# A change to a kernel

A Trainium2 kernel in raw Bass. Each change is traced through the code before it is run; then its result is given, and at the end why.

## The inputs

The reference program's inputs, by name, type and shape:

~~~text
x: float32 [1, 128, 256]
ctx_768: float32 [1, 12544, 192]
L0_xattn_Wq: float32 [256, 256]
L0_xattn_bq: float32 [256]
L0_xattn_Wk: float32 [192, 256]
L0_xattn_bk: float32 [256]
L0_xattn_Wv: float32 [192, 256]
L0_xattn_bv: float32 [256]
L0_xattn_W1: float32 [256, 512]
L0_xattn_b1: float32 [512]
L0_xattn_W2: float32 [512, 256]
L0_xattn_b2: float32 [256]
L0_attn_c_attn_w: float32 [256, 768]
L0_attn_c_attn_b: float32 [768]
L0_attn_c_proj_w: float32 [256, 256]
L0_attn_c_proj_b: float32 [256]
L0_ffn_Wg: float32 [256, 8]
L0_ffn_bg: float32 [8]
L0_ffn_W1: float32 [8, 256, 1024]
L0_ffn_b1: float32 [8, 1024]
L0_ffn_W2: float32 [8, 1024, 256]
L0_ffn_b2: float32 [8, 256]
L1_xattn_Wq: float32 [256, 1024]
L1_xattn_Wk: float32 [192, 1024]
L1_xattn_Wv: float32 [192, 1024]
L1_xattn_Wo: float32 [1024, 256]
L1_xattn_bo: float32 [256]
L1_attn_W: float32 [256, 256]
L1_ffn_router_kernel_DE: float32 [256, 8]
L1_ffn_kernel_gating_EDF: float32 [8, 256, 512]
L1_ffn_kernel_up_EDF: float32 [8, 256, 512]
L1_ffn_kernel_down_EFD: float32 [8, 512, 256]
~~~

## The kernel

This version passes the check below. Parts that the changes do not touch are left out, as marked.

~~~python
from contextlib import ExitStack
import numpy as np
import concourse.bass as bass
from concourse import mybir
F32 = mybir.dt.float32
F16 = mybir.dt.float16
ALU = mybir.AluOpType
ACT = mybir.ActivationFunctionType
AX = mybir.AxisListType
P = 128
EPS = 1e-5
H = 16
# ... lines 13 to 15 left out
class Settle:
    def __init__(self, engine, sem):
        self.engine, self.sem, self.n = engine, sem, 0
    def __call__(self, ins):
        self.n += 1
        ins.then_inc(self.sem, 1)
        self.engine.wait_ge(self.sem, self.n)
# ... lines 23 to 26 left out
def perceiver_kernel(nc, d, out):
    _, N_TOK, D = d["x"].shape
    _, M, C = d["ctx_768"].shape
# ... lines 30 to 32 left out
    assert N_TOK == P and D == 2 * P and C == 192 and M % P == 0
    NT = M // P
    CH = 7
# ... lines 36 to 44 left out
    with ExitStack() as ctx:
        def sb(name, shape, dt):
            return ctx.enter_context(nc.sbuf_tensor(name, shape, dt))
        def sem(name):
            return ctx.enter_context(nc.semaphore(name))
# ... lines 50 to 62 left out
        bias2 = tail[0:8, 0:D]
        wg = tail[:, 256:272].rearrange("p (a n) -> p a n", a=2)
        bias_rows = tail[0:8, 272:272 + D]
        wv16 = sb("wv16", [P, 4, 1024], F16)
        v16 = sb("v16", [P, 2 * 8 * 130], F16)
        cp = wv16[:, 0:2, :].rearrange("p a n -> p (a n)").bitcast(F32).rearrange("p (k n) -> p k n", k=4)
        W = sb("W", [P, 15680], F32)
        ctx32 = [W[:, 1536 + n * CW:1536 + (n + 1) * CW] for n in range(3)]
        x = sb("x_tok", [P, D], F32)
        xn = sb("xn", [P, D], F32)
# ... lines 73 to 83 left out
        ps = ctx.enter_context(nc.psum_tensor("ps", [P, 8, 512], F32))
# ... lines 85 to 87 left out
        quarter, ones32 = small[:, 48:50], small[:, 64:96]
        def dram(name, shape, dt=F16):
            return nc.dram_tensor(name, shape, dt, kind="Internal").ap()
        ld_x, ld_bias, ld_w, ld_w2, st_out = (sem(n) for n in ("ld_x", "ld_bias", "ld_w", "ld_w2", "st_out"))
        ld_exp0 = [sem(f"ld_exp0_{e}") for e in range(NE)]
        ld_exp1 = [sem(f"ld_exp1_{e}") for e in range(NE)]
        ld_ctx = [sem(f"ld_ctx{n}") for n in range(3)]
        ld_cp = sem("ld_cp")
        ld_keys = [sem(f"ld_keys{n}") for n in range(2)]
        ld_wv, ld_wk0 = sem("ld_wv"), sem("ld_wk0")
        st_val, ld_val = ([sem(f"{name}{n}") for n in range(2)] for name in ("st_val", "ld_val"))
        st_hi, st_low = ([sem(f"st_{part}{n}") for n in range(3)] for part in ("hi", "low"))
        POOL_SPLITS = 4
        COLS_IN, TAIL_IN, GATE_IN = 6 * 16, 13 * 16, 15 * 16
        EARLY = 40
        PROJ_IN = (16, 4 * 16)
        WV_IN = (2 * 16, 4 * 16)
        REST_IN = (3 * 16, 4 * 16)
        dve_own, pool_own = sem("dve_own"), sem("pool_own")
        bk_made = sem("bk_made")
        constants, rows_blank, keys_const = sem("constants"), sem("rows_blank"), sem("keys_const")
        col_blank, ident16_made, cols_turned, cols_made = (
            sem(n) for n in ("col_blank", "ident16_made", "cols_turned", "cols_made"))
        ctx_hi_cast, ctx_split = sem("ctx_hi_cast"), sem("ctx_split")
        ab_turned, lo_turned = sem("ab_turned"), sem("lo_turned")
        hi_out, b_out, lo_out = (sem(n) for n in ("hi_out", "b_out", "lo_out"))
        ln_var, ln_rstd, ln_xn, ln_turned, ln_made = (
            sem(n) for n in ("ln_var", "ln_rstd", "ln_xn", "ln_turned", "ln_made"))
        q_projected, q_hi, q_low, q_placed = (sem(n) for n in ("q_projected", "q_hi", "q_low", "q_placed"))
        wk_scaled, wk_made, wv_made = sem("wk_scaled"), sem("wk_made"), sem("wv_made")
        max_scored, max_reduced, max_copied, max_merged, maxima_made, shift_made, shift_turned, rows_made = (
            sem(n) for n in ("max_scored", "max_reduced", "max_copied", "max_merged", "maxima_made", "shift_made",
                             "shift_turned", "rows_made"))
        keys_summed, keys_hi, keys_low = (sem(n) for n in ("keys_summed", "keys_hi", "keys_low"))
        values_summed, values_hi, values_hi_act, values_made = (
            sem(n) for n in ("values_summed", "values_hi", "values_hi_act", "values_made"))
        values0_summed, values0_out = sem("values0_summed"), sem("values0_out")
        sums_read = sem("sums_read")
        scored, exped, low_made, weighed, att_made = (
            sem(n) for n in ("scored", "exped", "low_made", "weighed", "att_made"))
        wo_turned, wo_in, att_parts = sem("wo_turned"), sem("wo_in"), sem("att_parts")
        low_placed = sem("low_placed")
        outT_made, outT_turned = sem("outT_made"), sem("outT_turned")
# ... lines 131 to 136 stand in the diff
        hid_summed, hid_made, hid_act, exp_summed, exp_added = (
            sem(n) for n in ("hid_summed", "hid_made", "hid_act", "exp_summed", "exp_added"))
        CL, row = {}, 0
        for name, n in (("L0_xattn_bq", 2), ("L0_xattn_bk", 2), ("L0_xattn_bv", 2), ("L0_xattn_b1", 4),
                        ("L0_attn_c_attn_b", 4), ("L0_ffn_b1", NE * F0 // P)):
            CL[name] = row
            row += n
        BR = {name: n for n, name in enumerate(("L0_xattn_b2", "L0_attn_c_attn_b", "L0_attn_c_proj_b",
                                                "L1_xattn_bo", "L0_ffn_bg"))}
        def col(name, i):
            return cols[:, CL[name] + i:CL[name] + i + 1]
        def row_select(name):
            return ident[0:8, BR[name]:BR[name] + 1].to_broadcast([8, P])
        class XA:
            pass
        L0, L1 = XA(), XA()
        L0.n, L0.dh, L0.hp, L0.inner = 0, 16, 8, 256
        L0.wq, L0.wk, L0.wv = W[:, 0:512], W[:, 512:1024], W[:, 1024:1536]
        L0.wk16 = wv16[:, :, 256:512]
        L0.wv_low = wv16[:, 3, 0:256], wv16[:, 3, 512:768]
        L0.running = W[:, 5568:9152].bitcast(F16).rearrange("p (h k) -> p h k", h=H // 2)
        L0.k_parts = [W[:, 9152 + 448 * n:9152 + 448 * (n + 1)].bitcast(F16) for n in range(6)]
        L0.copied = [p16_flat[:, n * CLEN:(n + 1) * CLEN] for n in range(3)]
        L0.dram = dram("keys0_hi", (256, M)), dram("keys0_low", (256, M))
        L0.apart, L0.shift_rows = 4, slice(96, 128)
        L1.n, L1.dh, L1.hp, L1.inner = 1, 64, 2, 1024
        L1.wq, L1.wk = stage[:, 0:2048], stage[:, 2048:4096]
        L1.wv, L1.wo = stage[:, 0:2048], stage[:, 2048:4096]
        L1.wv_low = wv16[:, 3, :], q_max[:, 0:1024]
        L1.wk16 = spare.rearrange("p (a n) -> p a n", a=4)
# ... lines 167 to 171 left out
        L1.apart, L1.shift_rows = 1, slice(64, 96)
# ... lines 173 to 297 left out
        values_dram = dram("values0", (NCH, P, VROW), F32)
        O0_BANK, T0_BANK = 6, 7
        KW1 = [[W[:, o:o + 3584].bitcast(F16).rearrange("p (h k) -> p h k", h=8) for o in (7168 * n, 7168 * n + 3584)]
               for n in range(2)]
        O1_BANK = 5
        def s_bank(i):
            return ps[:, i % 3, :]
        def v_bank(i):
            return ps[:, 3 + i % 2, 0:L1.gw]
        def n_scored1(g, t, j):
            return 2 * NT + (g * NT + t) * 2 + j + 1
        def out_cols(h):
            o = (h % L1.per_bank) * L1.vw
            return ps[:, O1_BANK + h // L1.per_bank, o:o + L1.vw]
        def p_split(part, b, j):
            o = (2 * part + b) * 1024 + j * 512
            return p16_flat[:, o:o + 512]
        E0_STAGE = stage[:, 0:2048], stage[:, 2048:4096]
        E0_VALUES = W[:, 11200:13248], W[:, 13248:15296]
        E0_KEYS = W[:, 0:2048], W[:, 2048:4096]
        E0_PROBS = W[:, 4096:6144], p16_flat.bitcast(F32)
        EXPERT0 = 2 * (E0_STAGE, E0_VALUES, E0_KEYS, E0_PROBS)
        halves = [t[:, n * (M // 2):(n + 1) * (M // 2)].bitcast(F32) for n in range(2) for t in (ctxT_a_hi, ctxT_a_lo, ctxT_b)]
        EXPERT1 = [r[:, 0:3072] for r in halves] + [W[:, 0:3072], W[:, 3072:6144]]
        wa, wr = by_rows(W[:, 14336:14848], 2, D), by_rows(W[:, 14848:14864], 2, NE)
        sa_attT = scratch[:, 0:2 * P].rearrange("p (a q) -> p a q", a=2)
        ff_hT = scratch[:, 256:256 + 4 * P].rearrange("p (a q) -> p a q", a=4)
        q_half = scratch[:, 0:512].rearrange("p (j a q) -> p j a q", j=2, a=2)
        kT = scratch[:, 512:768].rearrange("p (a q) -> p a q", a=2)
        sa_prob = scratch[:, 768:768 + 2048].rearrange("p (s q) -> p s q", s=H)
# ... lines 328 to 335 stand in the diff
        prob, mask = scratch[:, 0:128], scratch[:, 128:256]
        probT, va_rows = scratch[:, 256:384], scratch[0:1, 384:768]
# ... lines 338 to 347 stand in the diff
                sp.dma_start(by_rows(region, a, n), src.rearrange("(a p) n -> p a n", p=P)).then_inc(s, 16)
            def load_split(s, region, src):
                n = src.shape[1]
                sp.dma_start(region[:, 0:n], src[0:P, :]).then_inc(s, 16)
                sp.dma_start(region[0:CB, n:2 * n], src[P:C, :]).then_inc(s, 16)
            ctx_dram = d["ctx_768"][0].rearrange("(p t) c -> p (t c)", p=P)
            def load_chunk(c):
                if c >= 3:
                    sp.wait_ge(ctx_hi_cast, c - 2)
                    sp.wait_ge(ctx_split, c - 2)
                sp.dma_start(ctx32[c % 3], ctx_dram[:, c * CW:(c + 1) * CW]).then_inc(ld_ctx[c % 3], 16)
            def store_keys(L, b):
                c, i = L.blocks[b]
                n = L.k0 + b
                rows, ks = slice(i * P, (i + 1) * P), slice(c * CLEN, (c + 1) * CLEN)
                sp.wait_ge(keys_hi, n + 1)
                sp.dma_start(L.dram[0][rows, ks], k_part(L, b, 0)).then_inc(st_hi[n % 3], 16)
                sp.wait_ge(keys_low, n + 1)
                sp.dma_start(L.dram[1][rows, ks], k_part(L, b, 1)).then_inc(st_low[n % 3], 16)
            def wait_stores(L, c, g=0):
                for n, value in enumerate(part_stores(L, c, g)):
                    sp.wait_ge(st_hi[n], value)
                    sp.wait_ge(st_low[n], value)
            def load_keys0(c):
                wait_stores(L0, c)
                if c >= 2:
                    sp.wait_ge(scored, 2 * (c - 1) * CH)
                for r, part in enumerate((0, 1, 0)):
                    src = L0.dram[part][:, c * CLEN:(c + 1) * CLEN].rearrange("(s p) k -> p s k", p=32)
                    sp.dma_start(KW0[c % 2][32 * r:32 * (r + 1), :, :], src).then_inc(ld_keys[c % 2], 16)
            def store_values(c):
                for u, own in enumerate((slice(0, 4 * VT0), slice(4 * VT0, VROW))):
                    sp.wait_ge(values0_out, 4 * c + 2 * u + 2)
                    sp.dma_start(values_dram[c, :, own], v_out[:, own]).then_inc(st_val[u], 16)
# ... lines 382 to 387 left out
            def load_keys1(n):
# ... lines 389 to 395 left out
                ks, rows = slice(c * CLEN, (c + 1) * CLEN), slice(g * 512, (g + 1) * 512)
# ... lines 397 to 412 left out
            sp.dma_start(col_in[b1:b1 + NE * NF, :],
                         d["L0_ffn_b1"].rearrange("e (r n) -> (e r) n", n=P)).then_inc(ld_bias, 16)
            load_chunk(1)
            load_split(ld_wv, L0.wv, d["L0_xattn_Wv"])
            load_chunk(2)
            for c in range(NCH):
                if c + 3 < NCH:
                    load_chunk(c + 3)
                for i in range(L0.nI):
                    store_keys(L0, c * L0.nI + i)
                if c:
                    store_values(c - 1)
                if c in (4, 5):
                    load_values0(c - 4)
            sp.wait_ge(ctx_split, NCH)
            sp.wait_ge(lo_turned, NCH)
            load_keys0(0)
            load_keys0(1)
            sp.wait_ge(tail_blank, 1)
            for name, lo, w in (("L0_xattn_b2", 0, D), ("L0_attn_c_attn_b", 2 * D, D), ("L0_attn_c_proj_b", 0, D),
                                ("L1_xattn_bo", 0, D), ("L0_ffn_bg", 0, NE)):
                sp.dma_start(bias_rows[BR[name]:BR[name] + 1, 0:w],
                             d[name].rearrange("(a n) -> a n", a=1)[:, lo:lo + w]).then_inc(ld_bias, 16)
            load_blocks(ld_bias, tail[:, 256:272], d["L0_ffn_Wg"])
            sp.dma_start(bias2, d["L0_ffn_b2"]).then_inc(ld_bias, 16)
            store_values(NCH - 1)
            sp.wait_ge(maxima_made, 1)
            wait_stores(L0, NCH - 1)
            load_blocks(ld_w2, W[:, W1_OFF:], d["L0_xattn_W1"])
# ... lines 442 to 450 stand in the diff
            for c in range(2, NCH):
                load_keys0(c)
                load_values0(c)
            sp.wait_ge(scored, 2 * NT)
            load_expert0(0)
            load_expert0(2)
            sp.wait_ge(weighed, NT)
            load_expert0(1)
            load_expert0(3)
            for e in range(4):
                sp.wait_ge(exp_summed, e + 1)
                load_expert0(e + 4)
            sp.wait_ge(exp_summed, 5)
            load_blocks(ld_w, L1.wq, d["L1_xattn_Wq"])
            load_split(ld_w, L1.wk, d["L1_xattn_Wk"])
            sp.wait_ge(q_projected, 3)
            sp.wait_ge(wk_made, 2)
            load_split(ld_wv, L1.wv, d["L1_xattn_Wv"])
            load_blocks(ld_w2, L1.wo, d["L1_xattn_Wo"])
            def load_part1(e, n):
                name = ("L1_ffn_kernel_gating_EDF", "L1_ffn_kernel_up_EDF", "L1_ffn_kernel_down_EFD")[n]
                load_blocks(ld_exp1[e], EXPERT1[e][:, 1024 * n:1024 * (n + 1)], d[name][e])
            def load_expert1(e):
                for n in range(3):
                    load_part1(e, n)
            for b in range(L1.nB):
                store_keys(L1, b)
                if 0 <= b - EARLY < 24:
                    if b == EARLY:
# ... lines 480 to 504 left out
        def gpsimd(pool):
# ... lines 506 to 510 left out
            def split_weights16(w, dst, n, low=None):
                top, rest = w[:, 0:n], w[0:CB, n:2 * n]
                settle(pool.tensor_scalar(top, top, VS, None, ALU.mult))
                settle(pool.tensor_copy(dst[:, 0, :], top))
                settle(pool.tensor_tensor(dst[:, 1, :], top, dst[:, 0, :], ALU.subtract))
                settle(pool.tensor_scalar(rest, rest, VS, None, ALU.mult))
# ... lines 517 to 547 left out
            pool.tensor_scalar(bk_scaled, cols[:, bk:bk + 2], VS, None, ALU.mult).then_inc(bk_made, 1)
            pool.wait_ge(bk_made, 1)
            for g in range(2):
                pool.wait_ge(q_hi, g + 1)
                pool.tensor_tensor(q_two[:, g * 1024:(g + 1) * 1024].rearrange("p (h q) -> p h q", h=8),
                                   bc(q_rest[:, g, :], 1, [P, 8, P]), bc(head16[:, :], 2, [P, 8, P]),
                                   ALU.mult).then_inc(q_low, 1)
                pool.wait_ge(q_low, g + 1)
            hi, low, stack = (t.rearrange("p (g s n) -> p g s n", g=2, s=4) for t in (q_max, q_two, q_one))
            for i in range(4):
                rows = slice(32 * i, 32 * (i + 1))
# ... lines 559 to 582 left out
            pool.memset(bias_rows, 0.0).then_inc(tail_blank, 1)
# ... lines 584 to 589 left out
            pool.wait_ge(step_pe, PE_B2)
# ... lines 591 to 601 left out
            for j in range(2):
                rows = slice(64 * j, 64 * (j + 1))
# ... lines 604 to 626 left out
        def tensor(pe):
            def mm(out_, lhsT, rhs, start, stop, **kw):
                return pe.matmul(out_, lhsT, rhs, start=start, stop=stop, **kw)
            def turn_xn(k, bank):
                pe.wait_ge(ln_xn, k + 1)
                pe.transpose(ps[:, bank, 0:P], xn[:, 0:P], ident[:, :])
                pe.transpose(ps[:, bank, P:2 * P], xn[:, P:2 * P], ident[:, :]).then_inc(ln_turned, 1)
# ... lines 634 to 643 left out
            def turn_ab(c, slot):
# ... lines 645 to 649 left out
                for t in range(CH):
                    s = slice(t * P, (t + 1) * P)
# ... lines 652 to 660 left out
            def project_keys(L, b, slot):
                c, i = L.blocks[b]
                ws = slice(i * P, (i + 1) * P)
# ... lines 664 to 669 left out
                for n, (k0, k1) in enumerate(banks):
                    ks = slice(c * CLEN + k0, c * CLEN + k1)
# ... lines 672 to 676 left out
                for n, (k0, k1) in enumerate(banks):
                    rows = slice(n * CB, (n + 1) * CB)
# ... lines 679 to 681 left out
            def value_products(o, k, wv_low, vs):
                ks = slice(k * P, (k + 1) * P)
# ... lines 684 to 688 left out
            def values0(c, u, slot):
                pe.wait_ge(wv_made, 1)
                a, b = VPARTS[u]
                for t in range(a, b):
                    k = c * CH + t
                    ins = value_products(ps[:, 2 * slot, (t - a) * L0.gw:(t - a + 1) * L0.gw], k, L0.wv_low,
                                         slice(0, L0.gw))
                ins.then_inc(values0_summed, 1)
            def score_pair(L, c, h, slots):
                b = L.place[c, h // L.hp]
                pe.wait_ge(keys_hi, L.k0 + b + 1)
                for n in range(MAXB):
                    for j in range(2):
                        rows, hj = slice(64 * j, 64 * (j + 1)), h + j * L.apart
# ... lines 703 to 736 left out
            def score0(t, j):
                n, c = 2 * t + j, t // CH
                bank = n % 3 * 2
# ... lines 740 to 743 left out
                own = slice(t % CH * P, (t % CH + 1) * P)
                for i in range(4):
                    s = 4 * j + i
                    ins = mm(ps[:, bank + i // 2, i % 2 * 256:(i % 2 + 1) * 256], KW0[c % 2][:, s, own],
                             q_one[:, s * 256:(s + 1) * 256], True, True)
                ins.then_inc(scored, 1)
            def weigh0(t):
# ... lines 751 to 754 left out
                for k in range(4):
                    for i in range(4):
                        h = 4 * k + i
                        v0 = t % CH * VT0 + h * VW0
                        ins = mm(ps[32 * i:32 * (i + 1), O0_BANK, k * P:(k + 1) * P], v_in[c % 2][:, v0:v0 + 32],
# ... lines 760 to 779 left out
            def score1(g, t, j):
# ... lines 781 to 787 left out
                own = slice(t % CH * P, (t % CH + 1) * P)
                both, hi = KW1[n % 2]
                for k in range(4):
                    hh = 4 * j + k
                    qs = slice((8 * g + hh) * P, (8 * g + hh + 1) * P)
                    o = s_bank(i)[:, k * P:(k + 1) * P]
                    mm(o, both[:, hh, own], q_one[:, qs], True, False)
                    ins = mm(o, hi[:, hh, own], q_two[:, qs], False, True)
                ins.then_inc(scored, 1)
            def weigh1(g, t):
# ... lines 798 to 806 left out
                for h in range(8):
# ... lines 808 to 810 left out
                    hh = slice(h % 4 * P, (h % 4 + 1) * P)
# ... lines 812 to 815 left out
            def attend1():
# ... lines 817 to 820 left out
                for g in range(2):
                    for t in range(NT + 1):
                        if t < NT:
# ... lines 824 to 835 left out
                            value_products(v_bank(i), t, L1.wv_low, slice(g * L1.gw, (g + 1) * L1.gw)).then_inc(values_summed, 1)
# ... lines 837 to 860 left out
            ins.then_inc(step_pe, 1)
# ... lines 862 to 864 left out
            pe.wait_ge(step_dve, D_AT)
            w1, w2 = wview(W1_OFF, 2, 512), wview(W2_OFF, 4, D)
# ... lines 867 to 869 left out
            ins.then_inc(step_pe, 1)
            mm(ps[:, 2, 0:D], row_select("L0_xattn_b2"), bias_rows, True, False)
            add_causal(1)
            pe.wait_ge(step_dve, D_HID)
            for f in range(4):
                ins = mm(ps[:, 2, 0:D], ff_hT[:, f, :], w2[:, f, :], False, f == 3)
            ins.then_inc(step_pe, 1)
            add_causal(2)
            add_causal(3)
            turn_xn(1, 0)
            ca = wview(CA_OFF, 2, 3 * D)
            mm(ps[:, 2, 0:D], row_select("L0_attn_c_attn_b"), bias_rows, True, False)
            pe.wait_ge(ln_made, 2)
            for bank, first in ((1, 0), (3, 2)):
                for n in range(2):
                    w = slice((first + n) * P, (first + n + 1) * P)
                    for a in range(2):
                        ins = mm(ps[:, bank, n * P:(n + 1) * P], ca[:, a, w], xnT[:, a, :], a == 0, a == 1)
                ins.then_inc(step_pe, 1)
            for a in range(2):
                ins = mm(ps[:, 2, 0:D], xnT[:, a, :], ca[:, a, 2 * D:3 * D], False, a == 1)
            ins.then_inc(step_pe, 1)
            pe.wait_ge(step_dve, D_Q)
            pe.wait_ge(step_act, A_K)
            for a in range(2):
                for j in range(2):
                    for r in range(4):
                        rows, n = slice(32 * r, 32 * (r + 1)), 2 * a + j
                        ins = mm(ps[:, 4 + r, n * P:(n + 1) * P], q_half[rows, j, a, :], kT[rows, a, :], False, True,
# ... lines 899 to 924 stand in the diff
            pe.wait_ge(ln_made, 3)
            for a in range(2):
                ins = mm(ps[:, 1, 0:NE], xnT[:, a, :], wg[:, a, :], False, a == 1)
            ins.then_inc(gate_in, 1)
            def hidden0(e):
                b = e % 2
                w1 = by_rows(EXPERT0[e][0], 2, F0)
                pe.wait_ge(ld_exp0[e], 32)
                if e >= 2:
                    pe.wait_ge(hid_made, 2 * (e - 1))
                for k in range(NF // 4):
                    for j in range(4):
                        f = 4 * k + j
                        for a in range(2):
                            ins = mm(ps[:, 2 + 2 * b + k, j * P:(j + 1) * P], w1[:, a, f * P:(f + 1) * P], xnT[:, a, :],
                                     a == 0, a == 1)
                    ins.then_inc(hid_summed, 1)
            def down0(e):
                b = e % 2
                w2 = by_rows(EXPERT0[e][1], NF, D)
                pe.wait_ge(hid_made, 2 * (e + 1))
                if e >= 2:
                    pe.wait_ge(exp_added, e - 1)
                for f in range(NF):
                    ins = mm(ps[:, 6 + b, 0:D], hT2[b][:, f, :], w2[:, f, :], f == 0, f == NF - 1)
                ins.then_inc(exp_summed, 1)
            for e in range(NE + 1):
                if e < NE:
                    hidden0(e)
                if e == 0:
                    pe.wait_ge(gate_made, 1)
                    pe.transpose(ps[0:8, 0, 0:P], g_w, ident[:, :]).then_inc(step_pe, 1)
                if e == 1:
                    pe.wait_ge(step_act, A_WT)
                    mm(ps[:, 1, 0:D], wT, bias2, True, True).then_inc(step_pe, 1)
# ... lines 960 to 964 left out
            wo = by_rows(L1.wo, 8, D)
            pe.wait_ge(ld_w2, REST_IN[1])
            pe.wait_ge(wo_in, 1)
            mm(ps[:, 4, 0:D], row_select("L1_xattn_bo"), bias_rows, True, False)
            for a in range(4):
                mm(ps[:, 4, 0:D], attT1[:, a, :], wo[:, a, :], False, False)
# ... lines 971 to 977 left out
            for a in range(4, 8):
                if a in (4, 7):
                    pe.wait_ge(wo_in, 2 if a == 4 else 3)
                ins = mm(ps[:, 4, 0:D], attT1[:, a, :], wo[:, a, :], False, a == 7)
            ins.then_inc(step_pe, 1)
# ... lines 983 to 986 left out
            ins.then_inc(step_pe, 1)
            wsum, vac = small[:, 20:22], small[:, 18:19]
            pe.wait_ge(step_dve, D_VROWS)
# ... lines 990 to 993 left out
            ins.then_inc(step_pe, 1)
            pe.wait_ge(step_act, A_VT)
            mm(ps[:, 3, 0:D], probT, xn[:, :], True, False)
            mm(ps[:, 3, 0:D], va_rows[:, 0:P], va_rows[:, P:3 * P], False, True).then_inc(step_pe, 1)
# ... lines 998 to 1014 left out
            def down1(e):
                b = e % 2
                wdn = by_rows(EXPERT1[e][:, 2048:3072], NF1, D)
# ... lines 1018 to 1020 left out
                for f in range(NF1):
                    ins = mm(ps[:, 6 + b, 0:D], fuse[b][:, f, :], wdn[:, f, :], f == 0, f == NF1 - 1)
# ... lines 1023 to 1028 left out
        def scalar(act):
            def exp(out_, in_, scale=1.0):
                return act.activation(out_, in_, ACT.Exp, scale=scale)
            def copy_xnT(k, bank):
                act.wait_ge(ln_turned, k + 1)
                act.copy(xnT[:, :, :], ps[:, bank, 0:2 * P].rearrange("p (a b) -> p a b", a=2)).then_inc(ln_made, 1)
            def cast_chunk(c):
# ... lines 1036 to 1038 left out
                act.copy(ctx16[c % 4][:, :, 0:C],
                         ctx32[c % 3].rearrange("p (t c) -> p t c", t=CH)).then_inc(ctx_hi_cast, 1)
            def keys_out(L, b, slot):
# ... lines 1042 to 1051 left out
                else:
                    ins = act.copy(dst, src)
                ins.then_inc(keys_hi, 1)
            def copy_maxima(L, c, h, slot):
# ... lines 1056 to 1064 left out
                act.copy(dst.rearrange("p (n k) -> p n k", n=banks), src).then_inc(max_copied, 1)
            def values0_copy(c, u, slot):
# ... lines 1067 to 1072 left out
                act.copy(dst[:, :, 0:L0.dh], src[:, 0:(b - a) * H, :]).then_inc(values0_out, 1)
            def first_pass(L):
                for i, (kind, n, h) in enumerate(TURNS[L.n]):
                    if kind == "ab":
# ... lines 1077 to 1079 left out
                        act.copy(ctxT_a_hi[:, n * CLEN:(n + 1) * CLEN],
                                 ps[:, i % 4 * 2, :].bitcast(F16)[:, 0:CLEN]).then_inc(hi_out, 1)
                    elif kind == "keys":
                        if L is L0 and n == 0:
                            act.wait_ge(cols_turned, 1)
                            act.copy(cols[:, :], ps[:, 3, 0:P]).then_inc(cols_made, 1)
# ... lines 1086 to 1104 left out
            def attend1():
# ... lines 1106 to 1110 left out
                for g in range(2):
                    for t in range(NT):
                        i = g * NT + t
                        if i % 2:
# ... lines 1115 to 1117 left out
                            act.copy(v_tile(i)[:, :, 0:L1.dh],
                                     v_bank(i).rearrange("p (h c) -> p h c", h=8)).then_inc(values_hi_act, 1)
                        for j in range(2):
                            bank = s_bank(2 * i + j)
                            act.wait_ge(scored, n_scored1(g, t, j))
                            if i >= 2:
                                act.wait_ge(weighed, NT + i - 1)
                            exp(p_split(0, t % 2, j), bank, 1.0 / VS)
                            exp(bank, bank, 1.0 / VS).then_inc(exped, 1)
            def gate(k, second):
                act.wait_ge(gate_pr, 1 if k == 0 else 2)
                exp(g_pr, g_pr).then_inc(gate_exped, 1)
                if second:
                    act.wait_ge(gate_pr, 3)
                    exp(g_pr, g_pr).then_inc(gate_exped, 1)
            copy_xnT(0, 6)
            cast_chunk(0)
            cast_chunk(1)
            attend0()
            copy_xnT(1, 0)
            act.wait_ge(step_pe, PE_K)
            for a in range(2):
                ins = act.activation(kT[:, a, :], ps[:, 3, a * P:(a + 1) * P], ACT.Identity,
                                     bias=col("L0_attn_c_attn_b", 2 + a))
            ins.then_inc(step_act, 1)
            act.wait_ge(step_pe, PE_V)
            act.copy(v_tok[:, 0:D], ps[:, 2, 0:D]).then_inc(step_act, 1)
            for r in range(4):
                act.wait_ge(sa_centred, r + 1)
                own = sa_prob[:, 4 * r:4 * (r + 1), :]
                exp(own, own).then_inc(sa_exped, 1)
# ... lines 1149 to 1154 stand in the diff
                b = e % 2
                for k in range(NF // 4):
                    act.wait_ge(hid_summed, 2 * e + k + 1)
                    if e >= 2:
                        act.wait_ge(exp_summed, e - 1)
                    for j in range(4):
                        f = 4 * k + j
                        ins = act.activation(hT2[b][:, f, :], ps[:, 2 + 2 * b + k, j * P:(j + 1) * P],
                                             ACT.Gelu_apprx_tanh, bias=col("L0_ffn_b1", e * NF + f))
                    ins.then_inc(hid_made, 1)
            for e in range(NE):
                gelu0(e)
                if e == 0:
                    act.wait_ge(step_pe, PE_WT)
                    act.copy(wT, ps[0:8, 0, 0:P]).then_inc(step_act, 1)
            act.wait_ge(ld_w, PROJ_IN[1])
            act.wait_ge(rows_blank, 2)
            wk_b = L1.wk[0:CB, 1024:2048]
            act.activation(L1.wk16[:, 0, :], L1.wk[:, 0:1024], ACT.Copy, scale=VS)
            act.activation(L1.wk16[0:CB, 2, :], wk_b, ACT.Copy, scale=VS)
            act.activation(L1.wk16[CB:P, 2, :], wk_b, ACT.Copy, scale=VS).then_inc(wk_scaled, 1)
            copy_xnT(3, 6)
            act.wait_ge(q_projected, 3)
            act.wait_ge(rows_blank, 3)
            by_head = q_max.rearrange("p (b i j q) -> p b i j q", b=2, i=4, j=2)
            q4 = ps[:, 6:8, :].rearrange("p b (i q) -> p b i q", i=4)
            for j in range(2):
                rows = slice(64 * j, 64 * (j + 1))
                act.activation(by_head[rows, :, :, j, :], q4[rows], ACT.Copy, scale=0.125).then_inc(q_hi, 1)
            attend1()
            for n, (a, b, bank) in enumerate(((0, 4, 3), (4, 7, 0), (7, 8, 1))):
                act.wait_ge(wo_turned, n + 1)
                act.copy(attT1[:, a:b, :], ps[:, bank, 0:(b - a) * P].rearrange("p (a q) -> p a q", q=P)).then_inc(wo_in, 1)
            copy_xnT(4, 0)
            act.wait_ge(step_dve, D_VCEN)
            exp(prob, prob).then_inc(step_act, 1)
            act.wait_ge(step_pe, PE_VT)
            act.copy(probT, ps[:, 2, 0:P])
            act.copy(va_rows, ps[0:1, 2, P:4 * P]).then_inc(step_act, 1)
# ... lines 1194 to 1201 left out
        def vector(dve):
# ... lines 1203 to 1207 left out
            def tt(out_, a, b, op):
                return dve.tensor_tensor(out_, a, b, op)
            def layernorm(k):
# ... lines 1211 to 1215 left out
                ts(xn[:, :], x[:, :], mv[:, 0:1], rstd, ALU.subtract, ALU.mult).then_inc(ln_xn, 1)
            def residual(bank, value, n):
                dve.wait_ge(step_pe, value)
                tt(x[:, :], ps[:, bank, 0:D], x[:, :], ALU.add).then_inc(x_made, 1)
                dve.wait_ge(x_made, n)
            def split_chunk(c):
# ... lines 1222 to 1224 left out
                tt(ctx16[c % 4][:, :, C:2 * C], whole, ctx16[c % 4][:, :, 0:C], ALU.subtract).then_inc(ctx_split, 1)
            def keys_low_out(L, b, slot):
# ... lines 1227 to 1236 left out
                else:
                    ins = tt(low, src, hi, ALU.subtract)
                ins.then_inc(keys_low, 1)
            def merge(L, c, h):
# ... lines 1241 to 1244 left out
                own = L.running[:, among(L, h), :]
                tt(own, own, L.copied[m % 3], ALU.max).then_inc(max_merged, 1)
            def first_pass(L):
# ... lines 1248 to 1281 left out
                if L is L0:
# ... lines 1283 to 1287 left out
                    for _ in range(4):
                        w //= 2
                        settle(tt(L.running[:, :, 0:w], L.running[:, :, 0:w], L.running[:, :, w:2 * w], ALU.max))
# ... lines 1291 to 1293 left out
                    settle(ts(mx_all, mx_all, -1.0 / VS, EXP_SHIFT, ALU.mult, ALU.add))
                    settle(dve.tensor_copy(shift_hi, mx_all))
                    dve.tensor_copy(shift_pair[:, 0:H], shift_hi)
                    tt(shift_pair[:, H:2 * H], mx_all, shift_hi, ALU.subtract).then_inc(shift_made, 1)
# ... lines 1298 to 1300 left out
                    for n in range(2):
                        heads = slice(8 * n, 8 * (n + 1))
                        tt(q_one[rows, n * 1024:(n + 1) * 1024].rearrange("p (h q) -> p h q", h=8),
                           bc(ps[rows, O0_BANK, 0:P], 1, [32, 8, P]), bc(by16[rows, heads], 2, [32, 8, P]),
                           ALU.mult).then_inc(rows_made, 1)
            def maxima1(g):
                pairs, own = slice(4 * g, 4 * (g + 1)), slice(8 * g, 8 * (g + 1))
                last, mx, hi16 = small[:, 376 + 4 * g:380 + 4 * g], mx_all[:, own], shift_hi[:, own]
# ... lines 1309 to 1312 left out
                settle(tt(running[:, :, 0:MAXC], running[:, :, 0:MAXC], running[:, :, MAXC:2 * MAXC], ALU.max))
# ... lines 1314 to 1316 left out
                for _ in range(3):
                    w //= 2
                    settle(tt(heads[:, :, :, 0:w], heads[:, :, :, 0:w], heads[:, :, :, w:2 * w], ALU.max))
# ... lines 1320 to 1326 left out
                settle(tt(reduced, reduced, last, ALU.max))
                settle(ts(mx, mx, -1.0 / VS, EXP_SHIFT, ALU.mult, ALU.add))
                yield
                settle(dve.tensor_copy(hi16, mx))
                dve.tensor_copy(shift_pair[:, own], hi16)
                tt(shift_pair[:, H + 8 * g:H + 8 * (g + 1)], mx, hi16, ALU.subtract).then_inc(shift_made, 1)
            def add_shifts(g, bank):
                rows, heads = L1.shift_rows, slice(8 * g, 8 * (g + 1))
                dve.wait_ge(shift_turned, 2 + g)
                dve.wait_ge(rows_blank, 3)
                tt(q_two[rows, g * 1024:(g + 1) * 1024].rearrange("p (h q) -> p h q", h=8),
                   bc(ps[rows, bank, 0:P], 1, [32, 8, P]), bc(by16[rows, heads], 2, [32, 8, P]),
                   ALU.mult).then_inc(rows_made, 1)
            def place_q0():
                dve.wait_ge(q_projected, 2)
                dve.wait_ge(cols_made, 1)
                for g in range(2):
                    settle(ts(qT[:, g, :], ps[:, 7, g * P:(g + 1) * P], col("L0_xattn_bq", g), 0.25, ALU.add, ALU.mult))
                    settle(dve.tensor_copy(q_part[:, g, :], qT[:, g, :]))
                    tt(q_rest[:, g, :], qT[:, g, :], q_part[:, g, :], ALU.subtract)
                    tt(q_max[:, g * 1024:(g + 1) * 1024].rearrange("p (h q) -> p h q", h=8),
                       bc(q_part[:, g, :], 1, [P, 8, P]), bc(head16[:, :], 2, [P, 8, P]), ALU.mult).then_inc(q_hi, 1)
            def split_values1(i):
# ... lines 1350 to 1359 left out
                tt(v4[:, :, L1.dh + 2:L1.vw], vp, v4[:, :, 0:L1.dh], ALU.subtract).then_inc(values_made, 1)
            def normalise0():
# ... lines 1362 to 1366 left out
                settle(ts(inv, o[:, :, L0.dh], VS, None, ALU.mult))
                settle(dve.reciprocal(inv, inv))
                tt(att[:, 0:D].rearrange("p (h c) -> p h c", h=H), o[:, :, 0:L0.dh], bc(inv, 2, [P, H, L0.dh]),
                   ALU.mult).then_inc(att_made, 1)
            def normalise1(g):
# ... lines 1372 to 1374 left out
                for h0 in range(0, 8, per):
# ... lines 1376 to 1379 left out
                    ts(i, o[:, :, dh], VS, None, ALU.mult)
                    settle(dve.tensor_copy(a, o[:, :, 0:dh]))
                    if g:
                        dve.reciprocal(i, i)
                        settle(tt(a, o[:, :, dh + 2:vw], a, ALU.add))
                        tt(a, a, bc(i, 2, [P, nh, dh]), ALU.mult).then_inc(att_parts, 1)
                    else:
                        tt(a, o[:, :, dh + 2:vw], a, ALU.add).then_inc(sums_read, 1)
            def divide1():
                inv = small[:, 224:232]
                dve.wait_ge(sums_read, 3)
                settle(dve.reciprocal(inv, inv))
                a = att[:, 0:L1.gw].rearrange("p (h c) -> p h c", h=8)
                tt(a, a, bc(inv, 2, [P, 8, L1.dh]), ALU.mult).then_inc(att_made, 1)
                dve.wait_ge(att_made, 2)
            def attend0():
                first_pass(L0)
                dve.wait_ge(values0_out, 4 * NCH)
                dve.memset(cp, 0.0).then_inc(cp_blank, 1)
                settle(dve.tensor_reduce(quarter, head16[:, :].rearrange("p (a j) -> p j a", j=2), AX.X, ALU.add))
                ts(quarter, quarter, 0.25, None, ALU.mult)
                dve.memset(ones32, 1.0)
                normalise0()
            def attend1():
                first_pass(L1)
                second_maxima = maxima1(1)
                for g in range(2):
                    for t in range(NT):
# ... lines 1408 to 1411 left out
                        for j in range(2):
                            dve.wait_ge(exped, n_scored1(g, t, j))
                            tt(p_split(1, t % 2, j), s_bank(2 * i + j), p_split(0, t % 2, j),
# ... lines 1415 to 1419 left out
            def gate(k, bank, second):
# ... lines 1421 to 1423 left out
                logits = ps[:, bank, 0:NE]
# ... lines 1425 to 1429 left out
                settle(dve.reciprocal(tot, tot))
                settle(ts(g_pr, g_pr, tot, None, ALU.mult))
                pj, pe_ = bc(g_pr, 1, [P, NE, NE]), bc(g_pr, 2, [P, NE, NE])
                tt(g3, pj, pe_, ALU.is_gt)
                settle(tt(q3, pj, pe_, ALU.is_equal))
                settle(tt(q3, q3, lower[:, :, :], ALU.mult))
                settle(tt(g3, g3, q3, ALU.add))
# ... lines 1437 to 1444 left out
                settle(tt(g_w, g_pr, rank, ALU.mult))
# ... lines 1446 to 1448 left out
                settle(dve.reciprocal(tot, tot))
                ts(g_w, g_w, tot, None, ALU.mult).then_inc(gate_made, 1)
                dve.wait_ge(gate_made, k + 1)
            def add_expert(e, first):
                b = e % 2
                dve.wait_ge(exp_summed, first + e + 1)
                dve.scalar_tensor_tensor(out=x[:, :], in0=ps[:, 6 + b, 0:D], scalar=g_w[:, e:e + 1], in1=x[:, :],
                                         op0=ALU.mult, op1=ALU.add).then_inc(exp_added, 1)
                dve.wait_ge(exp_added, first + e + 1)
            dve.memset(col_in, 0.0).then_inc(col_blank, 1)
            dve.wait_ge(constants, 1)
            dve.tensor_copy(ident16[:, :], ident[:, :]).then_inc(ident16_made, 1)
            dve.tensor_reduce(by16[:, :], ident[:, :].rearrange("p (a h) -> p h a", h=H), AX.X, ALU.add)
            dve.wait_ge(ld_x, 16)
            layernorm(0)
            split_chunk(0)
            split_chunk(1)
            attend0()
            dve.wait_ge(step_pe, PE_AT)
            ts(sa_attT[:, 0, :], ps[:, 0, 0:P], col("L0_xattn_bv", 0), None, ALU.add)
            ts(sa_attT[:, 1, :], ps[:, 0, P:2 * P], col("L0_xattn_bv", 1), None, ALU.add).then_inc(step_dve, 1)
            dve.wait_ge(step_pe, PE_HID)
            for f in range(4):
                ins = ts(ff_hT[:, f, :], ps[:, 1, f * P:(f + 1) * P], col("L0_xattn_b1", f), 0.0, ALU.add, ALU.max)
            ins.then_inc(step_dve, 1)
            residual(2, PE_FFN, 1)
            layernorm(1)
            dve.memset(v_tok[:, D:D + 16], 0.0)
            dve.wait_ge(step_pe, PE_Q)
            for a in range(2):
                for j in range(2):
                    ins = ts(q_half[:, j, a, :], ps[:, 1, a * P:(a + 1) * P], col("L0_attn_c_attn_b", a),
                             quarter[:, j:j + 1], ALU.add, ALU.mult)
            ins.then_inc(step_dve, 1)
            mx = small[:, 16:32]
            dve.wait_ge(step_pe, PE_SC)
            for r in range(4):
                scores = ps[:, 4 + r, :].rearrange("p (n q) -> p n q", n=4)
# ... lines 1487 to 1499 stand in the diff
            for e in range(NE):
                add_expert(e, 0)
            layernorm(3)
            wk_a, wk_b = L1.wk[:, 0:1024], L1.wk[0:CB, 1024:2048]
            dve.wait_ge(ld_w, PROJ_IN[1])
            dve.wait_ge(wk_scaled, 1)
            dve.scalar_tensor_tensor(out=L1.wk16[:, 1, :], in0=wk_a, scalar=VS, in1=L1.wk16[:, 0, :],
                                     op0=ALU.mult, op1=ALU.subtract)
            for k in range(2):
                ins = dve.scalar_tensor_tensor(out=L1.wk16[k * CB:(k + 1) * CB, 3, :], in0=wk_b, scalar=VS,
                                               in1=L1.wk16[0:CB, 2, :], op0=ALU.mult, op1=ALU.subtract)
            ins.then_inc(wk_made, 1)
            dve.wait_ge(q_hi, 4)
            hi, low = (t.rearrange("p (b i j q) -> p b i j q", b=2, i=4, j=2) for t in (q_max, q_two))
            q4 = ps[:, 6:8, :].rearrange("p b (i q) -> p b i q", i=4)
            for j in range(2):
                rows = slice(64 * j, 64 * (j + 1))
                dve.scalar_tensor_tensor(out=low[0:CB, :, :, j, :], in0=q4[rows], scalar=0.125, in1=hi[rows, :, :, j, :],
                                         op0=ALU.mult, op1=ALU.subtract).then_inc(q_low, 1)
            attend1()
            wsum = small[:, 20:22]
            dve.wait_ge(ld_bias, GATE_IN)
            settle(dve.tensor_reduce(wsum, wa, AX.X, ALU.add))
            settle(ts(wsum, wsum, 0.01, None, ALU.mult))
            residual(4, PE_WO, 4)
            layernorm(4)
            tmx, ttot, vac, spr = small[:, 16:17], small[:, 17:18], small[:, 18:19], small[:, 19:20]
            dve.wait_ge(step_pe, PE_VS)
            settle(dve.tensor_reduce(tmx, ps[:, 1, 0:P], AX.X, ALU.max))
            ts(prob, ps[:, 1, 0:P], tmx, 1.0 / 16, ALU.subtract, ALU.mult).then_inc(step_dve, 1)
            dve.wait_ge(step_act, A_VEXP)
            settle(dve.tensor_reduce(ttot, prob, AX.X, ALU.add))
            settle(dve.reciprocal(ttot, ttot))
            settle(ts(prob, prob, ttot, None, ALU.mult))
            settle(ts(mask, prob, 0.01, None, ALU.is_lt))
            settle(tt(mask, mask, prob, ALU.mult))
            dve.tensor_reduce(vac, mask, AX.X, ALU.add)
            settle(tt(prob, prob, mask, ALU.subtract))
            settle(dve.tensor_reduce(spr, prob, AX.X, ALU.add))
            settle(ts(spr, spr, 1e-9, None, ALU.add))
            settle(dve.reciprocal(spr, spr))
            ts(prob, prob, spr, None, ALU.mult).then_inc(step_dve, 1)
            residual(3, PE_VY, 5)
            layernorm(5)
            gate(1, 1, True)
            for e in range(NE):
# ... lines 1546 to 1550 left out
                tt(fuse[b].rearrange("p f q -> p (f q)"), ps[:, 3 + 2 * b, :], sig[b], ALU.mult).then_inc(hid_made, 1)
# ... lines 1552 to 1577 left out
~~~

## The check

Each version is built for the chip and then run in the instruction-level simulator with its race detector on. The run must end, and the outputs must be finite and agree with the reference within bounds. A version can fail by a data race, a semaphore race, a deadlock, NaN or inf, wrong values, a read of memory that it has not written, or a refusal by the build. The simulator fills memory that was never written with NaN and refuses most reads of bytes that still belong to an earlier tile.

## Change 1, to the kernel above

~~~diff
--- before.py
+++ after.py
@@ -131,6 +131,7 @@
         tail_blank, cp_blank = sem("tail_blank"), sem("cp_blank")
         sa_centred, sa_exped, sa_turned, sa_copied = (
             sem(n) for n in ("sa_centred", "sa_exped", "sa_turned", "sa_copied"))
+        sa_summed, sa_weighed, sa_scaled = (sem(n) for n in ("sa_summed", "sa_weighed", "sa_scaled"))
         step_pe, step_act, step_dve = sem("step_pe"), sem("step_act"), sem("step_dve")
         gate_in, gate_exped, gate_made, gate_pr = (sem(n) for n in ("gate_in", "gate_exped", "gate_made", "gate_pr"))
         x_made = sem("x_made")
@@ -328,8 +329,8 @@
         sa_probT = scratch[:, 2816:2816 + 2048].rearrange("p (s q) -> p s q", s=H)
         v_tok = att[:, 512:512 + D + 16]
         per_sum, sa_out = scratch[:, 0:512], scratch[:, 512:1024]
-        def sa_slot(h):
-            return h % 8 // 2 * 4 + h // 8 * 2 + h % 2
+        def sa_head(r, i):
+            return 8 * (i // 2) + 2 * r + i % 2
         wT = scratch[0:8, 4480:4480 + P]
         hT2 = [scratch[:, 1024 * n:1024 * (n + 1)].rearrange("p (f q) -> p f q", f=NF) for n in range(2)]
         attT1 = scratch[:, 0:1024].rearrange("p (a q) -> p a q", a=8)
@@ -338,10 +339,10 @@
         fuse = [scratch[:, 1024 * n:1024 * n + NF1 * P].rearrange("p (f q) -> p f q", f=NF1) for n in range(2)]
         sig = [scratch[:, 1024 * n + 512:1024 * n + 512 + NF1 * P] for n in range(2)]
         g_pr, g_w = small[:, 240:248], small[:, 248:256]
-        PE_AT, PE_HID, PE_FFN, PE_Q, PE_K, PE_V, PE_SC, PE_SUM, PE_AV, PE_PR = range(1, 11)
-        PE_WT, PE_B2, PE_WO, PE_VS, PE_VT, PE_VY = range(11, 17)
+        PE_AT, PE_HID, PE_FFN, PE_Q, PE_K, PE_V, PE_SC, PE_PR = range(1, 9)
+        PE_WT, PE_B2, PE_WO, PE_VS, PE_VT, PE_VY = range(9, 15)
         A_K, A_VTOK, A_WT, A_VEXP, A_VT = range(1, 6)
-        D_AT, D_HID, D_Q, D_PT, D_ATT, D_VCEN, D_VROWS = range(1, 8)
+        D_AT, D_HID, D_Q, D_VCEN, D_VROWS = range(1, 6)
         def sync(sp):
             def load_blocks(s, region, src):
                 a, n = src.shape[0] // P, src.shape[1]
@@ -442,9 +443,9 @@
             load_blocks(ld_w2, W[:, W2_OFF:], d["L0_xattn_W2"])
             load_blocks(ld_w2, W[:, CA_OFF:], d["L0_attn_c_attn_w"])
             sp.wait_ge(cp_blank, 1)
-            proj = d["L0_attn_c_proj_w"].rearrange("(k i d) n -> i d k n", k=4, i=4)
+            proj = d["L0_attn_c_proj_w"].rearrange("(a k b d) n -> a b d k n", a=2, k=4, b=2)
             for i in range(4):
-                sp.dma_start(cp[32 * i:32 * i + 16, :, :], proj[i]).then_inc(ld_cp, 16)
+                sp.dma_start(cp[32 * i:32 * i + 16, :, :], proj[i // 2, i % 2]).then_inc(ld_cp, 16)
             def load_expert0(e):
                 load_blocks(ld_exp0[e], EXPERT0[e][0], d["L0_ffn_W1"][e])
                 load_blocks(ld_exp0[e], EXPERT0[e][1], d["L0_ffn_W2"][e])
@@ -899,26 +900,30 @@
                                  skip_group_check=True)
             ins.then_inc(step_pe, 1)
             pe.wait_ge(step_act, A_VTOK)
+            def quarter(r):
+                pe.wait_ge(sa_copied, r + 1)
+                for i in range(4):
+                    ins = mm(ps[32 * i:32 * (i + 1), 4 + r, 0:P], ones32, sa_probT[:, 4 * r + i, :], True, True)
+                ins.then_inc(sa_summed, 1)
+                for i in range(4):
+                    v0 = 16 * sa_head(r, i)
+                    ins = mm(ps[32 * i:32 * (i + 1), r, 0:P], v_tok[:, v0:v0 + 32], sa_probT[:, 4 * r + i, :],
+                             True, True)
+                ins.then_inc(sa_weighed, 1)
             for r in range(4):
                 pe.wait_ge(sa_exped, r + 1)
                 for n in range(4):
                     ins = pe.transpose(ps[:, r, n * P:(n + 1) * P], sa_prob[:, 4 * r + n, :], ident[:, :])
                 ins.then_inc(sa_turned, 1)
-            pe.wait_ge(sa_copied, 3)
-            pe.wait_ge(step_dve, D_PT)
-            for bank in (4, 5):
-                for k in range(4):
-                    for i in range(4):
-                        h = 4 * k + i
-                        lhsT = ones32 if bank == 4 else v_tok[:, h * 16:h * 16 + 32]
-                        ins = mm(ps[32 * i:32 * (i + 1), bank, k * P:(k + 1) * P], lhsT, sa_probT[:, sa_slot(h), :],
-                                 True, True)
-                ins.then_inc(step_pe, 1)
-            mm(ps[:, 6, 0:D], row_select("L0_attn_c_proj_b"), bias_rows, True, False)
+                if r:
+                    quarter(r - 1)
+            quarter(3)
             pe.wait_ge(ld_cp, 64)
-            pe.wait_ge(step_dve, D_ATT)
-            for k in range(4):
-                ins = mm(ps[:, 6, 0:D], sa_out[:, k * P:(k + 1) * P], cp[:, k, :], False, k == 3)
+            for r in range(4):
+                pe.wait_ge(sa_scaled, r + 1)
+                if r == 0:
+                    mm(ps[:, 4, 0:D], row_select("L0_attn_c_proj_b"), bias_rows, True, False)
+                ins = mm(ps[:, 4, 0:D], sa_out[:, r * P:(r + 1) * P], cp[:, r, :], False, r == 3)
             ins.then_inc(step_pe, 1)
             turn_xn(2, 0)
             mm(ps[:, 1, 0:NE], row_select("L0_ffn_bg"), bias_rows[:, 0:NE], True, False)
@@ -1149,6 +1154,8 @@
                 if r:
                     act.wait_ge(sa_turned, r)
                     act.copy(sa_probT[:, 4 * (r - 1):4 * r, :].rearrange("p n q -> p (n q)"), ps[:, r - 1, :]).then_inc(sa_copied, 1)
+            act.wait_ge(sa_turned, 4)
+            act.copy(sa_probT[:, 12:16, :].rearrange("p n q -> p (n q)"), ps[:, 3, :]).then_inc(sa_copied, 1)
             copy_xnT(2, 0)
             gate(0, False)
             def gelu0(e):
@@ -1487,13 +1494,13 @@
                 own = mx[:, 4 * r:4 * (r + 1)]
                 settle(dve.tensor_reduce(own, scores, AX.X, ALU.max))
                 tt(sa_prob[:, 4 * r:4 * (r + 1), :], scores, bc(own, 2, [P, 4, P]), ALU.subtract).then_inc(sa_centred, 1)
-            dve.wait_ge(sa_turned, 4)
-            dve.tensor_copy(sa_probT[:, 12:16, :].rearrange("p n q -> p (n q)"), ps[:, 3, :]).then_inc(step_dve, 1)
-            dve.wait_ge(step_pe, PE_SUM)
-            settle(dve.reciprocal(per_sum, ps[:, 4, :]))
-            dve.wait_ge(step_pe, PE_AV)
-            tt(sa_out, ps[:, 5, :], per_sum, ALU.mult).then_inc(step_dve, 1)
-            residual(6, PE_PR, 2)
+            for r in range(4):
+                own = slice(r * P, (r + 1) * P)
+                dve.wait_ge(sa_summed, r + 1)
+                settle(dve.reciprocal(per_sum[:, own], ps[:, 4 + r, 0:P]))
+                dve.wait_ge(sa_weighed, r + 1)
+                tt(sa_out[:, own], ps[:, r, 0:P], per_sum[:, own], ALU.mult).then_inc(sa_scaled, 1)
+            residual(4, PE_PR, 2)
             layernorm(2)
             gate(0, 1, False)
             residual(1, PE_B2, 3)
~~~

### Trace

1. Hunks in order.
   - Three new semaphores: `sa_summed`, `sa_weighed`, `sa_scaled`.
   - `sa_slot(h)` gives way to its inverse, `sa_head(r, i)`.
   - `PE_SUM`, `PE_AV`, `D_PT` and `D_ATT` go, and the later step numbers shift.
   - `proj` is rearranged and indexed `proj[i // 2, i % 2]`.
   - On the PE, `quarter(r)` writes sums to bank 4+r and weighted values to bank r. It is called one turn behind the transposes. The projection moves from bank 6 to bank 4.
   - ACT copies the last `sa_probT` quarter, which DVE did before.
   - DVE normalises by quarter, and `residual` reads bank 4.

2. Head numbering. The old map was `h % 8 // 2 * 4 + h // 8 * 2 + h % 2`. Slot 4r+i therefore means h%8//2 = r, h//8 = i//2, h%2 = i%2, so h = 8(i//2) + 2r + i%2, which is `sa_head`. Slot 0 is head 0, slot 6 (r=1, i=2) is head 10, and slot 15 is head 15. The old formula sends 10 to 1*4+1*2+0 = 6. The inverse is right.

3. Do the projection rows follow the new placement? In the output, partition 32i+d of column block r belongs to head 8(i//2)+2r+i%2. `"(a k b d) n -> a b d k n"` with a=2, k=4, b=2 makes d=16 from 256 rows, and source row ((4a+k)2+b)16+d is head 8a+2k+b. With a=i//2, b=i%2, k=r this is the same head. `proj[i // 2, i % 2]` is [16, 4, 256], and so is `cp[32 * i:32 * i + 16, :, :]`, because `cp` is 2048 fp16 seen as 1024 fp32 in 4×256. The innermost run stays contiguous. Rows 32i+16 to 32i+31 hold another head's finite products (zeros for head 15), and they meet the zeros of `dve.memset(cp, 0.0)`. The values agree.

4. Bounds of `v_tok[:, v0:v0 + 32]`: the largest v0 is 16*15 = 240, ending at 272 = D+16, the width of `v_tok`. Columns 256 to 271 come from `dve.memset(v_tok[:, D:D + 16], 0.0)`, ahead of the D_Q increment on DVE, and the PE waits for D_Q. The rest comes from the ACT copy behind `pe.wait_ge(step_act, A_VTOK)`, which stays. `ones32` is set in DVE's `attend0`, before that same D_Q increment.

5. Step counts. Surviving `step_pe` increments up to the change: AT, HID, FFN, Q, K, V, SC = 7. The two per-bank increments are gone, so the projection is 8 = PE_PR. After it come WT, B2, WO, VS, VT, VY, six increments for `range(9, 15)`. On DVE: AT 1, HID 2, Q 3; the removed `tensor_copy` and `tt` carried PT and ATT; then VCEN 4 and VROWS 5. All agree. No printed line still names a removed constant; left-out lines cannot be read for it.

6. Can the three-engine loop stall? DVE runs its four `sa_centred` increments first, waiting on nothing new. ACT r=0: exp, `sa_exped` 1. PE r=0: transposes, `sa_turned` 1. ACT r=1: exp, `sa_exped` 2, then it waits for `sa_turned` 1 and copies slots 0-3, `sa_copied` 1. PE r=1 needs only `sa_exped` 2, posts `sa_turned` 2, then `quarter(0)` needs `sa_copied` 1.
   Middle trip, PE r=2: `sa_exped` 3, which ACT posts right after `sa_copied` 1. Last trip, r=3: `sa_exped` 4, `sa_turned` 4, `quarter(2)` on `sa_copied` 3 (ACT r=3 copy after `sa_turned` 3). Then `quarter(3)` waits for `sa_copied` 4, which ACT's new copy gives after `act.wait_ge(sa_turned, 4)`. DVE's second loop consumes `sa_summed` and `sa_weighed` 1 to 4, and the PE then waits for `sa_scaled`. No PE wait on `sa_scaled` precedes `quarter(3)`, so there is no cycle.

7. Does `quarter(r)` overwrite live PSUM? Bank r holds transposes that ACT reads; the copy's own increment is `sa_copied` r+1, and `pe.wait_ge(sa_copied, r + 1)` comes first. Bank 4+r holds scores read by DVE's reduce and subtract. The subtract increments `sa_centred` r+1, ACT's exp waits on it, and so on through `sa_exped`, `sa_turned` and `sa_copied`. The chain reaches the PE before the sums.

8. Bank meetings between engines. The Trainium skill's page PSUM — Partial Sum Buffer says that two engines in one bank and quadrant collide even at different columns. At PE `quarter(1)` the writes go to banks 5 and 1. ACT may be copying bank 2, since `sa_turned` 3 comes only after `quarter(1)`'s wait in program order or later, and DVE reads banks 4 and 0. DVE reads bank 4+r only after `sa_summed` r+1, when the PE has gone on to bank r, and bank r only after `sa_weighed` r+1. Correcting one detail: at `quarter(1)` the PE has already posted `sa_turned` 3 in turn r=2, so ACT can indeed be in bank 2; it is still apart from 5 and 1. The transposes of turn r+1 go to bank r+1, which DVE reads only after that quarter's products.

9. Bank 4 is reused for the projection. With r=0, `pe.wait_ge(sa_scaled, 1)` precedes the bias matmul with start True. The increment sits on the multiply, which follows the settled reciprocal of `ps[:, 4, 0:P]`, so DVE is done there. The start clears only bank 4's bits; DVE's remaining reads are banks 5-7 and 1-3. Four further matmuls accumulate over the same 256 columns, stop at r == 3. One group, opened once. Inside `quarter`, each start covers a distinct 32-partition quadrant and is complete in one matmul, so no partial sum can be lost.

10. Scratch overlaps. `per_sum` (0-511) lies on `q_half`, last read by the score matmuls, which DVE awaited at PE_SC. `sa_out` r=0,1 (512-767) lies on `kT`, the same readers. `sa_out` r=2,3 (768-1023) lies on `sa_prob` slots 0 and 1, read by the PE transposes of turn 0. DVE writes there after `sa_summed` 3, and the PE posted that after `sa_turned` 1 in its in-order matmul stream. Slots 12-15 of `sa_probT` are now written by ACT and read after `sa_copied` 4. No access is loose.

11. Operands. `reciprocal` reads PSUM and writes SBUF, settled before the multiply uses it; the multiply has one PSUM input. ACT's copy is [P, 512] from bank 3, the shape of four slots. The local `def quarter(r)` hides the outer `quarter` AP only inside `tensor`; its printed readers are in `vector`, whose closure is unaffected. Three more semaphores leave the printed names below the 256 on the core, of which some are reserved.

12. Later users. `turn_xn(2, 0)` waits for `ln_xn` 3, after `residual(4, PE_PR, 2)`, hence after every DVE read of banks 0-7 here. The gate's bank 1 and `hidden0`'s banks 2-5 come after it. ACT writes `hT2[0]` over `sa_out` after `hid_summed`, behind the PE's projection. `wT` on slot 13 follows PE_WT. `ld_cp` 64 is still awaited before `cp` is read.

13. Weighing: no fault was found. The riskiest new access is the weighted product written into bank r while ACT could still be copying its transposes, closed by `pe.wait_ge(sa_copied, r + 1)`; next is the bias matmul into bank 4, closed by `pe.wait_ge(sa_scaled, r + 1)`. The forecast is that this version passes.

Verdict before the run: it passes the check (chance of passing: 91 in 100).

### Result

The version passed the check. It also gave the right result on a Trainium2 chip.

## Why change 1 passed

A near version failed with a data race:

~~~text
PsumBankConflict: PSUM bank conflict (core 0): DVE READ(ps) and the earlier PE WRITE(ps) both use PSUM bank 4, partitions 0-31, and nothing orders them: the earlier instruction is PE instruction #4035 and engine DVE is only synchronized with PE instructions through #4034.
Prior Instruction I-6551 :  PE Matmult out=[dt.float32@ps_set+2176:[[4096, 32], [1, 128]]] in=[dt.float32@q_all_set+2816:[[5120, 128], [1, 128]], dt.float32@att_set+512:[[1024, 128], [1, 32]]] start_tensor_calc=True stop_tensor_calc=True tile_size=(128, 32) tile_position=(0, 0) 
[cut]
~~~

From that version to this one:

~~~diff
--- before.py
+++ after.py
@@ -908,5 +908,5 @@
                 for i in range(4):
                     v0 = 16 * sa_head(r, i)
-                    ins = mm(ps[32 * i:32 * (i + 1), 4 + r, P:2 * P], v_tok[:, v0:v0 + 32], sa_probT[:, 4 * r + i, :],
+                    ins = mm(ps[32 * i:32 * (i + 1), r, 0:P], v_tok[:, v0:v0 + 32], sa_probT[:, 4 * r + i, :],
                              True, True)
                 ins.then_inc(sa_weighed, 1)
@@ -918,10 +918,11 @@
                 if r:
                     quarter(r - 1)
-            mm(ps[:, 0, 0:D], row_select("L0_attn_c_proj_b"), bias_rows, True, False)
             quarter(3)
             pe.wait_ge(ld_cp, 64)
             for r in range(4):
                 pe.wait_ge(sa_scaled, r + 1)
-                ins = mm(ps[:, 0, 0:D], sa_out[:, r * P:(r + 1) * P], cp[:, r, :], False, r == 3)
+                if r == 0:
+                    mm(ps[:, 4, 0:D], row_select("L0_attn_c_proj_b"), bias_rows, True, False)
+                ins = mm(ps[:, 4, 0:D], sa_out[:, r * P:(r + 1) * P], cp[:, r, :], False, r == 3)
             ins.then_inc(step_pe, 1)
             turn_xn(2, 0)
@@ -1499,6 +1500,6 @@
                 settle(dve.reciprocal(per_sum[:, own], ps[:, 4 + r, 0:P]))
                 dve.wait_ge(sa_weighed, r + 1)
-                tt(sa_out[:, own], ps[:, 4 + r, P:2 * P], per_sum[:, own], ALU.mult).then_inc(sa_scaled, 1)
-            residual(0, PE_PR, 2)
+                tt(sa_out[:, own], ps[:, r, 0:P], per_sum[:, own], ALU.mult).then_inc(sa_scaled, 1)
+            residual(4, PE_PR, 2)
             layernorm(2)
             gate(0, 1, False)
~~~

The easiest place to break is the pair of writes in `quarter(r)`. `sa_summed` is posted after the four sums into `ps[32 * i:32 * (i + 1), 4 + r, 0:P]`. DVE may then run its reciprocal on bank 4+r while the PE goes on to the products.

The line that keeps this right sends the products to `ps[32 * i:32 * (i + 1), r, 0:P]`. DVE opens bank r only after `dve.wait_ge(sa_weighed, r + 1)`.

The near version put the products in bank 4+r, columns `P:2 * P`. Its message names a PE write at `ps_set+2176`. Since 2176 = 4*512 + 128, this is bank 4 from column 128, at tile position (0, 0), with `v_tok` weights at `att_set+512`: the first product of quarter 0. DVE was synchronized through #4034, likely the last sums matmul. The DVE read is likely the reciprocal of `ps[:, 4, 0:P]`.

The columns are disjoint, but the Trainium skill's page PSUM — Partial Sum Buffer says two engines in one bank and quadrant collide even at different addresses, and the message applies the same rule. Bank r is free of ACT by then: `pe.wait_ge(sa_copied, r + 1)` precedes the products.

The trace in hindsight. The forecast was right. Step 8 decided it: "DVE reads bank 4+r only after `sa_summed` r+1, when the PE has gone on to bank r" is exactly what the near version lacked.

One false phrase, in step 8: "`sa_turned` 3 comes only after `quarter(1)`'s wait in program order or later". In turn r=2 the transposes post `sa_turned` 3 first and `quarter(r - 1)` follows. The step then says so itself, and the bank conclusion stands.

Step 13 ranks the ACT copy in bank r as riskiest, while the near run failed on DVE in bank 4. The recounts hold: `sa_head`, v0 up to 240, eight and fourteen PE steps, five DVE steps, and `wT` at 4480 on slot 13. The pass settles step 5's doubt about left-out lines.

To carry over. When a block of PE work is split so that another engine starts on its first result early, check that the PE's next writes go to a different PSUM bank or quadrant from the one just released, or wait for that engine's reads, since disjoint columns of one bank and quadrant still collide.
